# A change to a kernel

A Trainium2 kernel in Tile for eight cores. Each change is traced through the code before it is run; then its result is given, and at the end why.

## The inputs

From the reference program:

~~~python
kernel_name = 'mk_prb_d1_jaxref_r8_92d24f'
~~~

The reference program's inputs, by name, type and shape, before any split over the cores:

~~~text
L0_attn_x: bfloat16 [2, 1024, 128]
L0_attn_in_proj_w: bfloat16 [4, 384, 128]
L0_attn_in_proj_b: bfloat16 [4, 384]
L0_attn_out_proj_w: bfloat16 [4, 128, 128]
L0_attn_out_proj_b: bfloat16 [4, 128]
L0_attn_ffn1_w: bfloat16 [4, 512, 128]
L0_attn_ffn1_b: bfloat16 [4, 512]
L0_attn_ffn2_w: bfloat16 [4, 128, 512]
L0_attn_ffn2_b: bfloat16 [4, 128]
L0_attn_ln1_w: bfloat16 [4, 128]
L0_attn_ln1_b: bfloat16 [4, 128]
L0_attn_ln2_w: bfloat16 [4, 128]
L0_attn_ln2_b: bfloat16 [4, 128]
L0_attn_final_w: bfloat16 [128]
L0_attn_final_b: bfloat16 [128]
L0_ffn_router_w: bfloat16 [128, 8]
L0_ffn_router_b: bfloat16 [8]
L0_ffn_w1: bfloat16 [8, 128, 512]
L0_ffn_b1: bfloat16 [8, 512]
L0_ffn_w2: bfloat16 [8, 512, 128]
L0_ffn_b2: bfloat16 [8, 128]
~~~

## The kernel

This version passes the check below. Parts that the changes do not touch are left out, as marked.

~~~python
import contextlib
import math
import concourse.bass as bass
import concourse.tile as tile
from concourse import mybir
BF = mybir.dt.bfloat16
F32 = mybir.dt.float32
I32 = mybir.dt.int32
U32 = mybir.dt.uint32
ALU = mybir.AluOpType
ACT = mybir.ActivationFunctionType
ET = mybir.EngineType
L, D, H, F, T, NB, NE = 4, 128, 16, 512, 1024, 2, 8
EPS = 1e-5
MASKED = -30000.0
SHIFT = 48.0
DEN_LO, DEN_HI = 1e-29, 1e34
QS = 1.0 / math.sqrt(8.0)
SLOPES = [2.0 ** (-0.5 * (h + 1)) for h in range(H)]
GROUPS = [list(range(8))]
VW = 32
SLOTS = [(1,), (2, 7), (3, 6), (4, 5), (0,)]
EXPERTS = {0: [0, 1], 1: [2, 3], 2: [4, 5], 3: [6, 7]}
def nq(kb):
    return 128 - 16 * kb
def input_shard_spec():
    return {}
def kernel(tc, ins, outs):
# ... lines 29 to 38 left out
    ):
        rstack = contextlib.ExitStack()
        rp = rstack.enter_context(tc.sbuf_pool(name="recv", bufs=1))
        def misc(dt=F32, name="misc"):
            return ps_m.tile([128, 2048 // (4 if dt == F32 else 2)], dt, name=name, tag="misc")
        def edge(b, dt, name):
            if b == 1:
                return misc(dt, name)
            return ps_o.tile([128, 2048 // (4 if dt == F32 else 2)], dt, name=name, tag="o")
        pid_sp = nc.sync.partition_id()
        pid_v = nc.vector.partition_id()
        xin = cp.tile([128, NB, 128], BF, name="xin")
# ... lines 51 to 53 left out
        wi_n = cp.tile([128, L, 3, 128], BF, name="wi_n")
        nc.scalar.dma_start(out=wi_n[:, 0], in_=g["attn_in_proj_w"][0].rearrange("(c o) d -> o c d", c=3))
        vec_n = cp.tile([8, 128], BF, name="vec_n")
        nc.scalar.dma_start(out=vec_n[0:4, :], in_=g["attn_ln1_w"][:, :])
        nc.scalar.dma_start(out=vec_n[4:8, :], in_=g["attn_ln1_b"][:, :])
        pb_n = cp.tile([4, 384], BF, name="pb_n")
        nc.scalar.dma_start(out=pb_n[:], in_=g["attn_in_proj_b"][:, :])
        wo_n = cp.tile([128, L, 128], BF, name="wo_n")
        nc.sync.dma_start(out=wo_n[:], in_=g["attn_out_proj_w"][:, :, :].rearrange("l o i -> o l i"))
        vec2_n = cp.tile([56, 128], BF, name="vec2_n")
# ... lines 64 to 67 left out
        w1_n = cp.tile([128, L, 4, 128], BF, name="w1_n")
        w2_n = cp.tile([128, L, 512], BF, name="w2_n")
        nc.sync.dma_start(out=w1_n[:, 0], in_=g["attn_ffn1_w"][0].rearrange("(c f) d -> f c d", c=4))
        nc.sync.dma_start(out=w2_n[:, 0], in_=g["attn_ffn2_w"][0])
        bo_bc = cp.tile([128, L, 128], BF, name="bo_bc")
        nc.sync.dma_start(out=bo_bc[:], in_=g["attn_out_proj_b"][:, :].partition_broadcast(128))
        rw = cp.tile([128, NE], BF, name="rw")
        nc.sync.dma_start(out=rw[:], in_=g["ffn_router_w"][:, :])
        rb = cp.tile([128, NE], BF, name="rb")
        nc.sync.dma_start(out=rb[:], in_=g["ffn_router_b"][:].partition_broadcast(128))
        b2_bc = cp.tile([128, L, 128], BF, name="b2_bc")
        nc.sync.dma_start(out=b2_bc[:], in_=g["attn_ffn2_b"][:, :].partition_broadcast(128))
        mb2 = cp.tile([NE, 128], BF, name="mb2")
        nc.sync.dma_start(out=mb2[:], in_=g["ffn_b2"][:, :])
        fb = cp.tile([128, 128], BF, name="fb")
        nc.sync.dma_start(out=fb[:], in_=g["attn_final_b"][:].partition_broadcast(128))
        w1e = cp.tile([128, NE, 512], BF, name="w1e")
        w2e = cp.tile([128, NE, 4, 128], BF, name="w2e")
        def load_experts(es):
            for e in es:
                nc.sync.dma_start(out=w1e[:, e], in_=g["ffn_w1"][e])
                nc.sync.dma_start(out=w2e[:, e], in_=g["ffn_w2"][e].rearrange("(c f) d -> f c d", c=4))
        def load_layer(l):
            nc.sync.dma_start(out=wi_n[:, l], in_=g["attn_in_proj_w"][l].rearrange("(c o) d -> o c d", c=3))
            nc.sync.dma_start(out=w1_n[:, l], in_=g["attn_ffn1_w"][l].rearrange("(c f) d -> f c d", c=4))
            nc.sync.dma_start(out=w2_n[:, l], in_=g["attn_ffn2_w"][l])
# ... lines 94 to 99 left out
        fw = cp.tile([128, 128], BF, name="fw")
        nc.sync.dma_start(out=fw[:], in_=g["attn_final_w"][:].partition_broadcast(128))
        neg_half = cp.tile([128, 4], F32, name="neg_half")
        nc.gpsimd.memset(neg_half[:], -0.5)
        ident = cp.tile([128, 128], BF, name="ident")
        nc.gpsimd.memset(ident[:], 1.0)
        nc.gpsimd.affine_select(out=ident[:], in_=ident[:], compare_op=ALU.is_equal, fill=0.0,
                                base=0, pattern=[[-1, 128]], channel_multiplier=1)
        ctab = cp.tile([128, 8], F32, name="ctab")
        nc.gpsimd.iota(ctab[:], pattern=[[16, 8]], base=0, channel_multiplier=0,
                       allow_small_or_imprecise_dtypes=True)
        dist = cp.tile([128, 16], F32, name="dist")
        nc.gpsimd.iota(dist[:], pattern=[[1, 16]], base=0, channel_multiplier=-1,
                       allow_small_or_imprecise_dtypes=True)
        qpos = cp.tile([128, 8, 16], F32, name="qpos")
        nc.gpsimd.iota(qpos[:], pattern=[[128, 8], [1, 16]], base=0, channel_multiplier=0,
                       allow_small_or_imprecise_dtypes=True)
        hrow = cp.tile([128, 16], F32, name="hrow")
        nc.gpsimd.iota(hrow[:], pattern=[[1, 16]], base=0, channel_multiplier=0,
                       allow_small_or_imprecise_dtypes=True)
        pi = cp.tile([128, 1], I32, name="pi")
        nc.gpsimd.iota(pi[:], pattern=[[0, 1]], base=0, channel_multiplier=1)
        slopes = cp.tile([128, H], F32, name="slopes")
        for h in range(2):
            nc.gpsimd.memset(slopes[:, h:h + 1], SLOPES[h])
        for n in (2, 4, 8):
            nc.gpsimd.tensor_scalar(slopes[:, n:2 * n], slopes[:, 0:n], 2.0 ** (-n / 2), None, ALU.mult)
        kpos = cp.tile([128, 128], F32, name="kpos")
        nc.gpsimd.iota(kpos[:], pattern=[[1, 128]], base=0, channel_multiplier=0,
                       allow_small_or_imprecise_dtypes=True)
        kblk = cp.tile([128, 2, 8], F32, name="kblk")
        nc.gpsimd.iota(kblk[:], pattern=[[0, 2], [128, 8]], base=0, channel_multiplier=0,
                       allow_small_or_imprecise_dtypes=True)
        def ln_stats(x, tagp):
            st = wp.tile([128, 6], F32, name=f"st{tagp}", tag=f"st{tagp}")
            nc.vector.bn_stats(st[:], x)
            mv = wp.tile([128, 2], F32, name=f"mv{tagp}", tag=f"mv{tagp}")
            nc.vector.bn_aggr(mv[:], st[:])
            return mv
        def ln_apply(x, mv, out_t, tagp):
            ve = wp.tile([128, 1], F32, name=f"ve{tagp}", tag=f"ve{tagp}")
            nc.vector.tensor_scalar(ve[:], mv[:, 1:2], EPS, None, ALU.add)
            rs = wp.tile([128, 1], F32, name=f"rs{tagp}", tag=f"rs{tagp}")
            nc.gpsimd.tensor_tensor(rs[:], ve[:], neg_half[:, 0:1], ALU.pow)
            nc.vector.tensor_scalar(out_t, x, mv[:, 0:1], rs[:], ALU.subtract, ALU.mult)
        def ln(x, out_t, tagp):
            ln_apply(x, ln_stats(x, tagp), out_t, tagp)
        vecT = cp.tile([128, 20], F32, name="vecT")
        vecB = cp.tile([128, 8], BF, name="vecB")
        vec2T = cp.tile([128, 56], F32, name="vec2T")
        b1p = cp.tile([128, L, 512], BF, name="b1p")
        onesb = cp.tile([128, 128], BF, name="onesb")
        bob = cp.tile([128, L, 128], F32, name="bob")
        wiU = cp.tile([128, L, 384], BF, name="wiU")
        wiT = cp.tile([128, L, 384], BF, name="wiT")
        woT = cp.tile([128, L, 128], BF, name="woT")
        w1U = cp.tile([128, L, 512], BF, name="w1U")
        w2T = cp.tile([128, L, 4, 128], BF, name="w2T")
        bq = cp.tile([64, L, 2], F32, name="bq")
        lnq = cp.tile([128, L], F32, name="lnq")
        bv = cp.tile([128, L, 128], BF, name="bv")
        def prep_vec():
            p = misc(BF, "vecp")
            nc.tensor.transpose(p[:, 0:8], vec_n[:, :], ident[0:8, 0:8])
            nc.tensor.transpose(p[:, 8:12], pb_n[:, 256:384], ident[0:4, 0:4])
            for gp in range(2):
                nc.tensor.transpose(p[0:64, 12 + 4 * gp:16 + 4 * gp], pb_n[:, 64 * gp:64 * gp + 64], ident[0:4, 0:4])
            nc.vector.tensor_copy(vecT[:, 0:12], p[:, 0:12])
            nc.vector.tensor_copy(vecB[:], p[:, 0:8])
            nc.vector.tensor_scalar(lnq[:], vecT[:, 0:4], QS, None, ALU.mult)
            nc.vector.tensor_copy(vecT[0:64, 12:20], p[0:64, 12:20])
        def prep_vec2():
            p = misc(BF, "vec2p")
            nc.tensor.transpose(p[:, 0:56], vec2_n[:, :], ident[0:56, 0:56])
            nc.vector.tensor_copy(vec2T[:], p[:, 0:56])
        def prep_in(l):
            p = misc(BF, "wip")
            for c in range(3):
                nc.tensor.transpose(p[:, 128 * c:128 * c + 128], wi_n[:, l, c], ident[:])
            if l == 0:
                nc.scalar.copy(wiU[:, l], p[:, 0:384])
                nc.vector.tensor_scalar(wiT[:, l, 128:384], p[:, 128:384], vecT[:, l:l + 1], None, ALU.mult)
                nc.vector.tensor_scalar(wiT[:, l, 0:128], p[:, 0:128], lnq[:, l:l + 1], None, ALU.mult)
            else:
                nc.vector.tensor_copy(wiU[:, l], p[:, 0:384])
                nc.vector.tensor_scalar(wiT[:, l, 128:384], wiU[:, l, 128:384], vecT[:, l:l + 1], None, ALU.mult)
                nc.vector.tensor_scalar(wiT[:, l, 0:128], wiU[:, l, 0:128], lnq[:, l:l + 1], None, ALU.mult)
        def prep_inb(l):
            p2 = misc(F32, "wib")
            nc.tensor.matmul(p2[:, 0:1], wiU[:, l, 256:384], vecB[:, 4 + l:5 + l], start=True, stop=True)
            for gp in range(2):
                nc.tensor.matmul(p2[:, 1 + gp:2 + gp], wiU[:, l, 64 * gp:64 * gp + 128], vecB[:, 4 + l:5 + l],
                                 start=True, stop=True)
            for gp in range(2):
                nc.vector.tensor_scalar(bq[:, l, gp:gp + 1], p2[0:64, 1 + gp:2 + gp],
                                        vecT[0:64, 12 + 4 * gp + l:13 + 4 * gp + l], QS, ALU.add, ALU.mult)
            nc.vector.tensor_scalar(bv[:, l], vecT[:, 8 + l:9 + l].to_broadcast([128, 128]), p2[:, 0:1], None,
                                    ALU.add)
        def prep_o(l):
            p = misc(BF, "wop")
            nc.tensor.transpose(p[:, 0:128], wo_n[:, l], ident[:])
            nc.vector.tensor_copy(woT[:, l], p[:, 0:128])
        def prep_ob(l):
            p = misc(F32, "wob")
            nc.tensor.matmul(p[:, 0:128], bv[:, l], woT[:, l], start=True, stop=True)
            nc.vector.tensor_add(bob[:, l], p[:, 0:128], bo_bc[:, l])
        def prep_w1(l):
            p = misc(BF, "w1p")
            for c in range(4):
                nc.tensor.transpose(p[:, 128 * c:128 * c + 128], w1_n[:, l, c], ident[:])
            nc.vector.tensor_copy(w1U[:, l], p[:, 0:512])
        def prep_w2(l):
            p = misc(BF, "w2p")
            for c in range(4):
                nc.tensor.transpose(p[:, 128 * c:128 * c + 128], w2_n[:, l, 128 * c:128 * c + 128], ident[:])
            nc.vector.tensor_copy(w2T[:, l].rearrange("p a b -> p (a b)"), p[:, 0:512])
        def prep_w12(l):
            p = ps_s.tile([128, 2, 1024], BF, name="w12p", tag="s")
            for c in range(4):
                nc.tensor.transpose(p[:, 0, 128 * c:128 * c + 128], w1_n[:, l, c], ident[:])
            for c in range(4):
                nc.tensor.transpose(p[:, 1, 128 * c:128 * c + 128], w2_n[:, l, 128 * c:128 * c + 128], ident[:])
            for c in range(8):
                nc.tensor.transpose(p[:, c // 4, 512 + 128 * (c % 4):640 + 128 * (c % 4)], w1_n[:, l, c % 4], ident[:])
            nc.scalar.copy(w1U[:, l], p[:, 0, 0:512])
            nc.scalar.copy(w2T[:, l].rearrange("p a b -> p (a b)"), p[:, 1, 0:512])
        kr = [[rp.tile([128, 2048], BF, name=f"kr{l}{b}") for b in range(NB)] for l in range(L)]
        vr = [[rp.tile([128, 8 * 144 + VW], BF, name=f"vr{l}{b}") for b in range(NB)] for l in range(L)]
        vs = [rp.tile([128, 16, 9], BF, name=f"vs{b}") for b in range(NB)]
        fin = [rp.tile([64, 16, 128], BF, name=f"fin{b}") for b in range(NB)]
        flag_s = rp.tile([1, 16], BF, name="flag_s")
        flag_r = rp.tile([1, 8, 16], BF, name="flag_r")
        ones = cp.tile([128, 1], F32, name="ones")
        nc.gpsimd.memset(ones[:], 1.0)
        unsafe = cp.tile([1, 1], I32, name="unsafe")
        P = [rp.tile([128, 16, 128], BF, name=f"P{kb}") for kb in range(8)]
        shared = [t[0:64] for r in kr for t in r] + [t[:, 0:1152] for r in vr for t in r] + [t[:] for t in fin] + [flag_r[:]]
        with tc.collective(replica_groups=GROUPS, shared_outs=shared, sems=2 * L * NB + NB + 1) as cc:
            xres = [None, None]
            qexp = [None, None]
            xresb = [None, None]
            last_qe = [None, None]
            last_yT = [None, None]
            qes = [rp.tile([128, 16, 128], BF, name=f"qe{b}") for b in range(NB)]
            m8 = cp.tile([64, 8, 128], BF, name="m8")
            rec_all = rp.tile([128, L * NB, 16], F32, name="rec_all")
            def qkv_send(l, b, xh=None):
                if xh is None:
                    xh = wp.tile([128, 128], BF, name=f"xh{b}", tag=f"xh{b}")
                    ln(xres[b][:], xh[:], f"a{b}")
                    yield
                p = edge(b, BF, "xhTp")
                nc.tensor.transpose(p[:, 0:128], xh[:], ident[:])
                xT = wp.tile([128, 128], BF, name=f"xT{b}", tag=f"xT{b}")
                nc.vector.tensor_copy(xT[:], p[:, 0:128])
                yield
                p = edge(b, F32, "qkv")
                for gp in range(2):
                    nc.tensor.matmul(p[:, 128 * gp:128 * gp + 128], wiT[:, l, 128 + 64 * gp:256 + 64 * gp], xT[:],
                                     start=True, stop=True)
                nc.tensor.matmul(p[:, 256:384], xT[:], wiT[:, l, 256:384], start=True, stop=True)
                kT = wp.tile([64, 256], BF, name=f"kT{b}", tag=f"kT{b}")
                nc.vector.tensor_copy(kT[:].rearrange("p (j g k) -> p g k j", g=2, k=8),
                                      p[0:64, 0:256].rearrange("p (g k j) -> p g k j", g=2, k=8))
                ks, vsem = cc.sems[2 * (NB * l + b)], cc.sems[2 * (NB * l + b) + 1]
                cc.remote_dma_broadcast_einops(kr[l][b][0:64].rearrange("p (r f) -> p r f", r=8), kT[:],
                                               remote_sem=ks, repeat="R p f -> S p R f")
                p2 = edge(b, F32, "qp")
                for gp in range(2):
                    nc.tensor.matmul(p2[:, 128 * gp:128 * gp + 128], wiT[:, l, 64 * gp:64 * gp + 128], xT[:],
                                     start=True, stop=True)
                nc.vector.tensor_copy(vs[b][:, :, 0:8], p[:, 256:384].rearrange("p (h d) -> p h d", h=16))
                cc.remote_dma_broadcast_einops(vr[l][b][:, 0:1152].rearrange("p (k f) -> p k f", k=8), vs[b][:].rearrange("p h d -> p (h d)"),
                                               remote_sem=vsem, repeat="R (k j) f -> S (R j) k f", sizes={"k": 8})
                qT = wp.tile([64, 2, 128], BF, name=f"qT{b}", tag=f"qT{b}")
                qe = qes[b]
                nc.vector.tensor_tensor(qT[:], p2[0:64, 0:256].rearrange("p (g q) -> p g q", g=2),
                                        bq[:, l].unsqueeze(2).to_broadcast([64, 2, 128]), ALU.add)
                for gp in range(2):
                    last_qe[b] = nc.vector.tensor_tensor(qe[0:64, 8 * gp:8 * gp + 8], m8[:],
                                                         qT[:, gp].unsqueeze(1).to_broadcast([64, 8, 128]),
                                                         ALU.mult)
                qexp[b] = qe
                yield
            def bias_res(l, b):
                xb = wp.tile([128, 128], F32, name=f"xb{b}", tag=f"xb{b}")
                nc.gpsimd.tensor_add(xb[:], xres[b][:], bob[:, l])
                xresb[b] = xb
            sbuf_s = {}
            def warm(t, n, w=512):
                for _ in range(n):
                    nc.tensor.matmul(t[:, 0, 0:w], ident[:], w1e[:, 0, 0:w], start=True, stop=True)
            def scores(l, b, kbs, gp, s=None):
                if kbs == SLOTS[0] and gp == 0:
                    cc.wait_inc(cc.sems[2 * (NB * l + b)], 16, acquire=[kr[l][b][0:64]])
                if s is None:
                    s = ps_s.tile([128, 2, 512], F32, name="s", tag="s")
                off = 0
                for kb in kbs:
                    n = nq(kb)
                    for gi in range(2):
                        i = 2 * gp + gi
                        nc.tensor.matmul(s[:, gi, off:off + 4 * n].rearrange("p (h q) -> p h q", h=4),
                                         kr[l][b][:, 8 * gp + kb::16], qexp[b][:, 4 * i:4 * i + 4, 16 * kb:128],
                                         start=True, stop=(2 * gp + gi > 0))
                    if gp == 0:
                        nc.tensor.matmul(s[:, 0, off:off + 4 * n].rearrange("p (h q) -> p h q", h=4)[:, :, 0:16],
                                         ident[:], cmask[:], start=False, stop=True)
                    off += 4 * n
                sbuf_s[(b, kbs, gp)] = s
            def expo(b, kbs, gp):
                s = sbuf_s.pop((b, kbs, gp))
                off = 0
                for kb in kbs:
                    n = nq(kb)
                    pt = P[kb]
                    nc.scalar.activation(
                        pt[:, 8 * gp:8 * gp + 8, 16 * kb:128].rearrange("p (g h) q -> p g h q", g=2),
                        s[:, :, off:off + 4 * n].rearrange("p g (h q) -> p g h q", h=4), ACT.Exp)
                    off += 4 * n
                    h0 = 8 if gp else 4
                    pd = pt[:, h0:8 * gp + 8, 16 * kb:16 * kb + 16]
                    nc.vector.tensor_tensor(pd, pd, mmin[:].unsqueeze(1).to_broadcast([128, 8 * gp + 8 - h0, 16]),
                                            ALU.min)
            def av(l, b, kbs, gp, o):
                if kbs == SLOTS[0] and gp == 0:
                    cc.wait_inc(cc.sems[2 * (NB * l + b) + 1], 16, acquire=[vr[l][b][:, 0:1152]])
                for kb in kbs:
                    for h in range(8 * gp, 8 * gp + 8):
                        nc.tensor.matmul(o[:, VW * h:VW * h + VW], P[kb][:, h, :],
                                         vr[l][b][:, 144 * kb + 9 * h:144 * kb + 9 * h + VW],
                                         start=(kb == SLOTS[0][0] and h == 0), stop=(kb == SLOTS[-1][-1]), skip_group_check=True)
            def post1(l, b, o, res):
                ov = o[:, 0:16 * VW].rearrange("p (h d) -> p h d", d=VW)
                rec = rec_all[:, NB * l + b]
                den = wp.tile([128, 16], F32, name=f"den{b}", tag=f"den{b}")
                nc.vector.tensor_scalar(den[:], ov[:, :, 8], 1e-37, None, ALU.max)
                nc.vector.reciprocal(rec, den[:])
                at = wp.tile([128, 16, 8], BF, name=f"at{b}", tag=f"at{b}")
                nc.vector.tensor_tensor(at[:], ov[:, :, 0:8], rec.unsqueeze(2).to_broadcast([128, 16, 8]),
                                        ALU.mult)
                yield
                p = misc(BF, "aTp")
                nc.tensor.transpose(p[:, 0:128], at[:].rearrange("p h d -> p (h d)"), ident[:])
                aT = wp.tile([128, 128], BF, name=f"aT{b}", tag=f"aT{b}")
                nc.vector.tensor_copy(aT[:], p[:, 0:128])
                yield
                p = misc(F32, "yp")
                nc.tensor.matmul(p[:, 0:128], aT[:], woT[:, l], start=True, stop=True)
                x1 = wp.tile([128, 128], F32, name=f"x1{b}", tag=f"x1{b}")
                nc.vector.tensor_add(x1[:], p[:, 0:128], xresb[b][:])
                xh = wp.tile([128, 128], BF, name=f"yh{b}", tag=f"yh{b}")
                mv = ln_stats(x1[:], f"b{b}")
                yield
                ln_apply(x1[:], mv, xh[:], f"b{b}")
                yield
                hp = misc(F32, "hp")
                for c in range(4):
                    nc.tensor.matmul(hp[:, 128 * c:128 * c + 128], b1p[:, l, 128 * c:128 * c + 128], onesb[:],
                                     start=(c == 0), stop=False, skip_group_check=True)
                p = misc(BF, "yhTp")
                nc.tensor.transpose(p[:, 0:128], xh[:], ident[:])
                xT = wp.tile([128, 128], BF, name=f"yT{b}", tag=f"yT{b}")
                last_yT[b] = nc.vector.tensor_scalar(xT[:], p[:, 0:128], vec2T[:, 48 + l:49 + l], vec2T[:, 52 + l:53 + l],
                                        ALU.mult, ALU.add)
                yield
                for c in range(4):
                    nc.tensor.matmul(hp[:, 128 * c:128 * c + 128], w1U[:, l, 128 * c:128 * c + 128], xT[:],
                                     start=False, stop=(c == 3), skip_group_check=True)
                x1b = wp.tile([128, 128], F32, name=f"x1b{b}", tag=f"x1b{b}")
                nc.gpsimd.tensor_add(x1b[:], x1[:], b2_bc[:, l])
                res[b] = (x1b, hp)
                yield
            def post2(l, b, x1, hp, idle=None):
                gT = wp.tile([128, 512], BF, name=f"gT{b}", tag=f"gT{b}")
# ... lines 375 to 377 left out
                for c in range(4):
                    nc.tensor.matmul(p[:, 0:128], gT[:, 128 * c:128 * c + 128], w2T[:, l, c],
                                     start=(c == 0), stop=(c == 3))
                    if idle is not None and c < 3:
                        idle()
                x2 = wp.tile([128, 128], F32, name=f"x2{b}", tag=f"x2{b}")
                nc.vector.tensor_add(x2[:], p[:, 0:128], x1[:])
                xres[b] = x2
                if l + 1 < L:
                    yield from qkv_send(l + 1, b)
                    bias_res(l + 1, b)
                else:
                    yield from final(b)
            def final(b):
                mv = ln_stats(xres[b][:], f"f{b}")
                xc = wp.tile([128, 128], F32, name=f"xc{b}", tag=f"xc{b}")
                ve = wp.tile([128, 1], F32, name=f"vef{b}", tag=f"vef{b}")
                nc.vector.tensor_scalar(ve[:], mv[:, 1:2], EPS, None, ALU.add)
                rs = wp.tile([128, 1], F32, name=f"rsf{b}", tag=f"rsf{b}")
                nc.gpsimd.tensor_tensor(rs[:], ve[:], neg_half[:, 0:1], ALU.pow)
                nc.vector.scalar_tensor_tensor(xc[:], xres[b][:], mv[:, 0:1], fw[:], ALU.subtract, ALU.mult)
                yield
                xs = wp.tile([128, 128], BF, name=f"xs{b}", tag=f"xs{b}")
                nc.vector.scalar_tensor_tensor(xs[:], xc[:], rs[:], acc[b][:], ALU.mult, ALU.add)
                sem = cc.sems[2 * L * NB + b]
                cc.remote_dma_broadcast_einops(fin[b][:], xs[:], remote_sem=sem,
# ... lines 404 to 408 left out
            def check1():
                mm = wp.tile([128, 4], F32, name="mm", tag="mm")
                rv = rec_all[:].rearrange("p a h -> p (a h)")
                nc.vector.tensor_reduce(mm[:, 0:1], rv, mybir.AxisListType.X, ALU.max)
                nc.vector.tensor_reduce(mm[:, 1:2], rv, mybir.AxisListType.X, ALU.min)
                nc.vector.tensor_single_scalar(mm[:, 2:3], mm[:, 0:1], 1.0 / DEN_LO, ALU.is_le)
                nc.vector.tensor_single_scalar(mm[:, 3:4], mm[:, 1:2], 1.0 / DEN_HI, ALU.is_ge)
                ok = wp.tile([128, 1], F32, name="ok", tag="ok")
                nc.vector.tensor_mul(ok[:], mm[:, 2:3], mm[:, 3:4])
                return ok
            def check2(ok):
                p = misc(F32, "okp")
                nc.tensor.matmul(p[0:1, 0:1], ok[:], ones[:], start=True, stop=True)
                nc.vector.tensor_copy(flag_s[:], p[0:1, 0:1].to_broadcast([1, 16]))
                cc.remote_dma_broadcast_einops(flag_r[:], flag_s[:], remote_sem=cc.sems[2 * L * NB + NB],
                                               repeat="R p f -> S p R f")
            def check3():
                cc.wait_inc(cc.sems[2 * L * NB + NB], 16, acquire=[flag_r[:]])
                tot = wp.tile([1, 1], F32, name="tot", tag="tot")
                nc.vector.tensor_reduce(tot[:], flag_r[:, :, 0], mybir.AxisListType.X, ALU.add)
                nc.vector.tensor_single_scalar(unsafe[:], tot[:], 1024.0, ALU.is_lt)
            xn = [cp.tile([128, 128], F32, name=f"xn{b}") for b in range(NB)]
            acc = [cp.tile([128, 128], F32, name=f"acc{b}") for b in range(NB)]
            xnT = cp.tile([128, NB, 128], BF, name="xnT")
            xnTf = cp.tile([128, NB, 128], F32, name="xnTf")
            gates = [cp.tile([128, NE], F32, name=f"gate{b}") for b in range(NB)]
            startup = tc.manual_schedule(engines={ET.DVE})
            startup.__enter__()
            c16 = cp.tile([128, 1], F32, name="c16")
            nc.vector.tensor_copy(c16[:], ctab[:, bass.ds(pid_v, 1)])
            pf = cp.tile([128, 2], F32, name="pf")
            pj = cp.tile([128, 1], I32, name="pj")
# ... lines 441 to 443 left out
            m8s = cp.tile([64, 8], F32, name="m8s")
            nc.vector.tensor_scalar(m8s[:], hrow[0:64, 0:8], pf[0:64, 0:1], None, ALU.is_equal)
            cmask = cp.tile([128, 4, 16], BF, name="cmask")
            nc.vector.tensor_scalar(dist[:], dist[:], c16[:], 0.0, ALU.add, ALU.is_lt)
            nc.vector.tensor_scalar(cmask[:], dist[:].unsqueeze(1).to_broadcast([128, 4, 16]), MASKED, None, ALU.mult)
            mmin = cp.tile([128, 16], BF, name="mmin")
            nc.vector.tensor_scalar(mmin[:], dist[:], -3e38, 3e38, ALU.mult, ALU.add)
            e6 = cp.tile([128, 7], F32, name="e6")
            nc.vector.tensor_copy(e6[:, 0:6], ident[:, 64:70])
            nc.vector.tensor_scalar(e6[:, 6:7], e6[:, 5:6], -SHIFT, None, ALU.mult)
            sel = cp.tile([128, 6], F32, name="sel")
            nc.vector.tensor_add(sel[:, 0:3], e6[:, 0:6:2], e6[:, 1:6:2])
            nc.vector.tensor_add(sel[:, 3:5], e6[:, 0:2], e6[:, 2:4])
            nc.vector.tensor_scalar(kpos[:], kpos[:], sel[:, 0:1], sel[:, 2:3], ALU.mult, ALU.add)
            nc.vector.tensor_scalar(kblk[:], kblk[:], sel[:, 1:2], None, ALU.mult)
            nc.vector.tensor_scalar(qpos[:], qpos[:], c16[:], -1.0, ALU.add, ALU.add)
            qa = cp.tile([128, 128], BF, name="qa")
            nc.vector.tensor_scalar(qa[:], qpos[:].rearrange("p a b -> p (a b)"), e6[:, 4:5], 1.0, ALU.mult, ALU.add)
            shi = cp.tile([128, H], BF, name="shi")
            nc.gpsimd.tensor_copy(shi[:], slopes[:])
            smid = cp.tile([128, H], F32, name="smid")
            nc.gpsimd.tensor_sub(smid[:], slopes[:], shi[:])
            nc.gpsimd.tensor_scalar(e6[:, 5:6], e6[:, 4:5], -1.0, None, ALU.mult)
            taux = cp.tile([128, 3, H], F32, name="taux")
            nc.gpsimd.tensor_scalar(taux[:, 0], shi[:], sel[:, 3:4], None, ALU.mult)
            nc.gpsimd.tensor_scalar(taux[:, 1], smid[:], sel[:, 4:5], None, ALU.mult)
            nc.gpsimd.tensor_scalar(taux[:, 2], slopes[:], e6[:, 5:6], e6[:, 6:7], ALU.mult, ALU.add)
            nc.gpsimd.tensor_add(taux[:, 0], taux[:, 0], taux[:, 1])
            waux = cp.tile([128, H], BF, name="waux")
            nc.gpsimd.tensor_add(waux[:], taux[:, 0], taux[:, 2])
            wauxf = cp.tile([128, H], F32, name="wauxf")
            nc.gpsimd.tensor_copy(wauxf[:], waux[:])
            mvs = cp.tile([128, NB, 2], F32, name="mvs")
            vv = cp.tile([128, 2, NB], F32, name="vv")
            for b in range(NB):
                st = wp.tile([128, 6], F32, name="st0", tag="st0")
                nc.vector.bn_stats(st[:], xin[:, b])
                nc.vector.bn_aggr(mvs[:, b], st[:])
            nc.vector.tensor_scalar(vv[:, 0], mvs[:, :, 1], 1.0 + EPS, EPS * EPS, ALU.mult, ALU.add)
            nc.vector.tensor_scalar(vv[:, 1], mvs[:, :, 1], EPS, None, ALU.add)
            k00 = kr[0][0][64:128].rearrange("p (x g k) -> p x g k", g=2, k=8)
            def kaux(k):
                nc.scalar.activation(k00[:, :, :, k], kpos[64:128].unsqueeze(2).to_broadcast([64, 128, 2]),
                                     ACT.Identity, bias=kblk[64:128, 0, k:k + 1])
# ... lines 488 to 494 left out
            rss = cp.tile([128, 2, NB], F32, name="rss")
            for i in range(2):
                nc.gpsimd.tensor_tensor(rss[:, i], vv[:, i], neg_half[:, 0:2], ALU.pow)
            for b in range(NB):
                nc.gpsimd.memset(vs[b][:, :, 8], 1.0)
            for kb in range(1, 5):
                nc.gpsimd.memset(P[kb][:, :, 0:16 * kb], 0.0)
# ... lines 502 to 505 left out
            xh0 = [cp.tile([128, 128], BF, name=f"xh0{b}") for b in range(NB)]
# ... lines 507 to 510 left out
            for q in qkv0:
                next(q)
            prep_inb(0)
            for h in range(8):
                nc.scalar.activation(qes[0][64:128, h], qa[64:128], ACT.Copy, scale=wauxf[64:128, h:h + 1])
            next(qkv0[0])
            nc.vector.tensor_tensor(qes[0][64:128, 8:16], waux[64:128, 8:16].unsqueeze(2).to_broadcast([64, 8, 128]),
                                    qa[64:128].unsqueeze(1).to_broadcast([64, 8, 128]), ALU.mult)
            next(qkv0[1])
            nc.vector.tensor_copy(kr[0][1][64:128], kr[0][0][64:128])
            nc.vector.tensor_copy(qes[1][64:128], qes[0][64:128])
# ... lines 522 to 529 left out
            def gating(xf):
                p = misc(F32, "slp")
                nc.tensor.matmul(p[:, 0:NE], xf, rwf[:], start=True, stop=True)
                lg = wp.tile([128, NE], F32, name="slg", tag="slg")
                nc.vector.tensor_add(lg[:], p[:, 0:NE], rb[:])
                mx = wp.tile([128, 8], F32, name="smx", tag="smx")
                nc.vector.max(out=mx[:], in_=lg[:])
                ix = wp.tile([128, 8], U32, name="six", tag="six")
                nc.vector.max_index(out=ix[:], in_max=mx[:], in_values=lg[:])
                w = wp.tile([128, 8], F32, name="sgw", tag="sgw")
                nc.vector.tensor_copy(w[:, 0:2], ix[:, 0:2])
                nc.vector.tensor_sub(w[:, 2:3], mx[:, 1:2], mx[:, 0:1])
                nc.scalar.activation(w[:, 3:4], w[:, 2:3], ACT.Exp)
                nc.vector.tensor_scalar(w[:, 4:5], w[:, 3:4], 1.0, None, ALU.add)
                nc.vector.reciprocal(w[:, 5:6], w[:, 4:5])
                nc.vector.tensor_mul(w[:, 6:7], w[:, 5:6], w[:, 3:4])
                ga = wp.tile([128, 2, NE], F32, name="sga", tag="sga")
# ... lines 547 to 549 left out
                gs = wp.tile([128, NE], F32, name="sgg", tag="sgg")
                nc.vector.tensor_add(gs[:], ga[:, 0], ga[:, 1])
                return gs
            def router(b):
# ... lines 554 to 559 left out
                lg = wp.tile([128, NE], F32, name="lg", tag="lg")
                nc.vector.tensor_add(lg[:], p[:, 0:NE], rb[:])
                mx = wp.tile([128, 8], F32, name="mx", tag="mx")
                nc.vector.max(out=mx[:], in_=lg[:])
                ix = wp.tile([128, 8], U32, name="ix", tag="ix")
                nc.vector.max_index(out=ix[:], in_max=mx[:], in_values=lg[:])
                ixf = wp.tile([128, 2], F32, name="ixf", tag="ixf")
                nc.vector.tensor_copy(ixf[:], ix[:, 0:2])
                ee = wp.tile([128, 4], F32, name="ee", tag="ee")
                nc.vector.tensor_sub(ee[:, 0:1], mx[:, 1:2], mx[:, 0:1])
                return ixf, ee
            def router2(b, ixf, ee):
                nc.scalar.activation(ee[:, 1:2], ee[:, 0:1], ACT.Exp)
                nc.vector.tensor_scalar(ee[:, 2:3], ee[:, 1:2], 1.0, None, ALU.add)
                g2 = wp.tile([128, 2], F32, name="g2", tag="g2")
                nc.vector.reciprocal(g2[:, 0:1], ee[:, 2:3])
                nc.vector.tensor_mul(g2[:, 1:2], g2[:, 0:1], ee[:, 1:2])
                ga = wp.tile([128, NE], F32, name="ga", tag="ga")
                nc.vector.tensor_scalar(ga[:], hrow[:, 0:NE], ixf[:, 0:1], g2[:, 0:1], ALU.is_equal, ALU.mult)
                gb = wp.tile([128, NE], F32, name="gb", tag="gb")
                nc.vector.tensor_scalar(gb[:], hrow[:, 0:NE], ixf[:, 1:2], g2[:, 1:2], ALU.is_equal, ALU.mult)
                nc.vector.tensor_add(gates[b][:], ga[:], gb[:])
                gbf = wp.tile([128, NE], BF, name="gbf", tag="gbf")
# ... lines 583 to 585 left out
                gTs = wp.tile([NE, 128], BF, name="gTs", tag="gTs")
                nc.vector.tensor_copy(gTs[:], p[0:NE, 0:128])
                return gTs
            def router3(b, gTs):
                xfb = wp.tile([128, 128], F32, name="xfb", tag="xfb")
                nc.gpsimd.tensor_add(xfb[:], xin[:, b], fb[:])
                p = misc(F32, "gb2")
                nc.tensor.matmul(p[:, 0:128], gTs[:], mb2[:], start=True, stop=True)
                nc.vector.tensor_add(acc[b][:], p[:, 0:128], xfb[:])
            identf = cp.tile([128, 128], F32, name="identf")
            nc.gpsimd.tensor_copy(identf[:], ident[:])
            rwf = cp.tile([128, NE], F32, name="rwf")
            nc.gpsimd.tensor_copy(rwf[:], rw[:])
            def expert1(e):
                hp = ps_s.tile([128, 2, 512], F32, name="mh", tag="s")
                for c in range(4):
                    o = hp[:, c // 2, 256 * (c % 2):256 * (c % 2) + 256]
                    nc.tensor.matmul(o, w1e[:, e, 128 * c:128 * c + 128], xnT[:].rearrange("p a b -> p (a b)"),
                                     start=True, stop=True)
                return hp
            def expert2(e, hp):
                gt = wp.tile([128, 4, NB, 128], BF, name="gt", tag="gt")
                for c in range(4):
                    nc.scalar.activation(gt[:, c].rearrange("p b t -> p (b t)"),
                                         hp[:, c // 2, 256 * (c % 2):256 * (c % 2) + 256], ACT.Gelu,
                                         bias=vec2T[:, 16 + 4 * e + c:17 + 4 * e + c])
                return gt
            def expert3(e, gt, bs=range(NB), after=None, last=False):
                p = ps_s.tile([128, 512], F32, name="mo", tag="s") if last else misc(F32, "mo")
                for b in bs:
                    for c in range(4):
                        nc.tensor.matmul(p[:, 128 * b:128 * b + 128], gt[:, c, b], w2e[:, e, c],
                                         start=(c == 0), stop=(c == 3))
                with tc.issue_after(after.ins) if after is not None else contextlib.nullcontext():
                    for b in bs:
                        nc.vector.scalar_tensor_tensor(acc[b][:], p[:, 128 * b:128 * b + 128], gates[b][:, e:e + 1],
                                                       acc[b][:], ALU.mult, ALU.add)
            rt = {}
            side = {}
            def prep_b1():
                nc.gpsimd.memset(b1p[:], 0.0)
                nc.gpsimd.memset(onesb[:], 1.0)
                nc.sync.dma_start(out=b1p[0:1], in_=g["attn_ffn1_b"].rearrange("(o l) f -> o l f", o=1))
            def at_slot(l, i, f):
                side.setdefault((l, i), []).append(f)
# ... lines 631 to 638 left out
            for l in range(L - 1):
                for f, i in zip([prep_in, prep_inb, prep_o, prep_ob],
                                [12, 14, 16, 18] if l == 0 else [6, 8, 9, 10]):
                    at_slot(l, i, lambda f=f, l=l: f(l + 1))
            units = [(b, kbs, gp) for b in range(NB) for kbs in SLOTS for gp in range(2)]
            LAG = 2
            NU = len(units)
            late = None
            wt = None
            gts = []
            for l in range(L):
                es = EXPERTS[l]
                o = [ps_o.tile([128, 512], F32, name="o", tag="o") for _ in range(NB)]
                res = [None, None]
                for i in range(2):
                    scores(l, *units[i], s=wt if i == 0 else None)
                p0 = None
                for i in range(NU):
                    b, kbs, gp = units[i]
                    expo(b, kbs, gp)
                    if i + 2 < NU:
                        scores(l, *units[i + 2])
                    if late is not None and i in (0, 1, 2, 3):
                        next(late, None)
                    if gts and i in (4, 5):
                        expert3(*gts[0], bs=[i - 4])
                        if i == 5:
                            gts.pop()
                    if i >= LAG:
                        av(l, *units[i - LAG], o[units[i - LAG][0]])
                    for f in side.get((l, i), []):
                        f()
                    if i == 9 + LAG:
                        p0 = post1(l, 0, o[0], res)
                    if p0 is not None and i in (11, 12, 13, 14, 16, 17):
                        next(p0)
                c0 = post2(l, 0, *res[0])
                next(c0)
                for i in range(NU - LAG, NU):
                    av(l, *units[i], o[units[i][0]])
                hps = [expert1(es[0])]
                p1 = post1(l, 1, o[1], res)
                next(p1)
                gts = [(es[0], expert2(es[0], hps[0]))]
                next(p1)
                next(c0)
                next(p1)
                hps.append(expert1(es[1]))
                gts.append((es[1], expert2(es[1], hps[1])))
                wt = None
                if l + 1 < L:
                    prep_w12(l + 1)
                    wt = ps_s.tile([128, 2, 512], F32, name="s", tag="s")
                next(p1)
                if l + 1 < L:
                    next(c0)
                else:
                    expert3(*gts.pop(0), last=True)
                next(p1)
                if l + 1 < L:
                    next(c0)
                else:
                    expert3(*gts.pop(0), after=last_yT[1], last=True)
                next(p1, None)
                late = post2(l, 1, *res[1], idle=(lambda: warm(wt, 1, 256)) if l + 1 < L else None)
                next(late)
                if l + 1 < L:
                    expert3(*gts.pop(0), after=last_qe[0])
                else:
                    next(c0)
                    with tc.issue_after(last_yT[1].ins):
                        ok = check1()
                    check2(ok)
                next(late)
                next(c0, None)
            check3()
            for _ in late:
                pass
        def sq(ap):
            return ap.rearrange("p a d -> p (a d)")
        def row_stats(x):
            st = wp.tile([128, 6], F32, name="sst", tag="sst")
            nc.vector.bn_stats(st[:], x)
            mv = wp.tile([128, 3], F32, name="smv", tag="smv")
            nc.vector.bn_aggr(mv[:, 0:2], st[:])
            nc.vector.tensor_scalar(mv[:, 2:3], mv[:, 1:2], EPS, None, ALU.add)
            nc.gpsimd.tensor_tensor(mv[:, 2:3], mv[:, 2:3], neg_half[:, 0:1], ALU.pow)
            return mv
        def norm(x, o):
            mv = row_stats(x)
            nc.vector.tensor_scalar(o, x, mv[:, 0:1], mv[:, 2:3], ALU.subtract, ALU.mult)
        def transposed(x, o):
            p = misc(BF, "stp")
            nc.tensor.transpose(p[:, 0:128], x, ident[:])
            nc.vector.tensor_copy(o, p[:, 0:128])
        def safe_path(sp):
            NT = NB * 8
            xr = sp.tile([128, NT, 128], BF, name="xr")
            for b in range(NB):
                nc.sync.dma_start(out=xr[:, 8 * b:8 * b + 8], in_=g["attn_x"][b].rearrange("(i p) d -> p i d", p=128))
            pbt = sp.tile([128, L], F32, name="pbt")
# ... lines 740 to 742 left out
            X = sp.tile([128, NT, 128], F32, name="X")
            A = sp.tile([128, NT, 128], F32, name="A")
            xT = sp.tile([128, NT, 128], BF, name="xTs")
            at = sp.tile([128, NT, 128], BF, name="ats")
            dd = sp.tile([128, 1920], F32, name="dd")
# ... lines 748 to 751 left out
            nsl = sp.tile([128, H], F32, name="nsl")
            nc.vector.tensor_scalar(nsl[:], slopes[:], -1.0, None, ALU.mult)
            hm = sp.tile([128, H], F32, name="hm")
            nc.vector.tensor_scalar(hm[:], hrow[:], pf[:, 0:1], None, ALU.is_equal)
            with tc.For_i(0, NT, 1) as t:
# ... lines 757 to 759 left out
                xn1 = wp.tile([128, 128], F32, name="sx1", tag="sx1")
# ... lines 761 to 764 left out
                xf = wp.tile([128, 128], F32, name="sxf", tag="sxf")
                nc.vector.tensor_copy(xf[:], p[:, 0:128])
                xb = wp.tile([128, 128], BF, name="sxb", tag="sxb")
                nc.vector.tensor_copy(xb[:], xf[:])
                ga = gating(xf[:])
                gbf = wp.tile([128, NE], BF, name="sgb", tag="sgb")
# ... lines 771 to 773 left out
                gs = wp.tile([NE, 128], BF, name="sgs", tag="sgs")
# ... lines 775 to 779 left out
                for e in range(NE):
                    hp = misc(F32, "shp")
                    gt = wp.tile([128, 512], BF, name="sgt", tag="sgt")
# ... lines 783 to 787 left out
                    for c in range(4):
                        nc.tensor.matmul(p[:, 0:128], gt[:, 128 * c:128 * c + 128], w2e[:, e, c],
                                         start=(c == 0), stop=(c == 3))
                    nc.vector.scalar_tensor_tensor(at_, p[:, 0:128], ga[:, e:e + 1], at_, ALU.mult, ALU.add)
            for l in range(L):
                with tc.For_i(0, NT, 1) as t:
                    xh = wp.tile([128, 128], BF, name="sxh", tag="sxh")
                    norm(sq(X[:, bass.ds(t, 1)]), xh[:])
                    transposed(xh[:], sq(xT[:, bass.ds(t, 1)]))
                p = misc(F32, "sqb")
                nc.tensor.matmul(p[:, 0:1], wiU[:, l, 0:128], vecB[:, 4 + l:5 + l], start=True, stop=True)
                bqf = wp.tile([128, 1], F32, name="bqf", tag="bqf")
                nc.vector.tensor_scalar(bqf[:], p[:, 0:1], pbt[:, l:l + 1], QS, ALU.add, ALU.mult)
                for b in range(NB):
                    kT = sp.tile([128, 1024], BF, name="skT", tag="skT")
                    qT = sp.tile([128, 1024], BF, name="sqT", tag="sqT")
                    V = sp.tile([128, 8, 128], BF, name="sV", tag="sV")
                    for i in range(2):
                        xs = xT[:, 8 * b + 4 * i:8 * b + 4 * i + 4].rearrange("p a d -> p (a d)")
                        p = misc(F32, "skp")
                        nc.tensor.matmul(p[:], wiT[:, l, 128:256], xs, start=True, stop=True)
                        nc.vector.tensor_copy(kT[:, 512 * i:512 * i + 512], p[:])
                        p = misc(F32, "sqp")
                        nc.tensor.matmul(p[:], wiT[:, l, 0:128], xs, start=True, stop=True)
                        nc.vector.tensor_scalar(qT[:, 512 * i:512 * i + 512], p[:], bqf[:], None, ALU.add)
                    for kb in range(8):
                        p = misc(F32, "svp")
                        nc.tensor.matmul(p[:, 0:128], xT[:, 8 * b + kb], wiT[:, l, 256:384], start=True, stop=True)
                        nc.vector.tensor_copy(V[:, kb], p[:, 0:128])
                    with tc.For_i(0, H, 1) as h:
                        qm = sp.tile([128, 1024], BF, name="sqm", tag="sqm")
                        nc.vector.tensor_scalar(qm[:], qT[:], hm[:, bass.ds(h, 1)], None, ALU.mult)
                        vh = wp.tile([128, 8, 8], BF, name="svh", tag="svh")
                        nc.vector.tensor_copy(vh[:], V[:, :, bass.ds(h * 8, 8)])
                        for qt in range(8):
                            nk = 128 * (qt + 1)
                            s = ps_s.tile([128, 1024], F32, name="ss", tag="s")
# ... lines 825 to 828 left out
                            sb = sp.tile([128, 1024], F32, name="ssb", tag="ssb")
                            nc.vector.scalar_tensor_tensor(sb[:, 0:nk], dd[:, 896 - 128 * qt:896 - 128 * qt + nk],
                                                           nsl[:, bass.ds(h, 1)], s[:, 0:nk], ALU.mult, ALU.add)
                            sm = wp.tile([128, 4], F32, name="ssm", tag="ssm")
                            nc.vector.tensor_reduce(sm[:, 0:1], sb[:, 0:nk], mybir.AxisListType.X, ALU.max)
                            nc.vector.tensor_scalar(sm[:, 1:2], sm[:, 0:1], -1.0, None, ALU.mult)
                            pp = sp.tile([128, 1024], BF, name="spp", tag="spp")
                            nc.scalar.activation(pp[:, 0:nk], sb[:, 0:nk], ACT.Exp, bias=sm[:, 1:2],
                                                 accum_out=sm[:, 2:3])
                            nc.vector.reciprocal(sm[:, 3:4], sm[:, 2:3])
                            pT = sp.tile([128, 1024], BF, name="spT", tag="spT")
                            p = misc(BF, "sptp")
# ... lines 841 to 844 left out
                            o = ps_o.tile([128, 512], F32, name="so", tag="o")
# ... lines 846 to 850 left out
                with tc.For_i(0, NT, 1) as t:
                    xt = sq(X[:, bass.ds(t, 1)])
                    aT = wp.tile([128, 128], BF, name="saT", tag="saT")
                    ac = wp.tile([128, 128], BF, name="sac", tag="sac")
# ... lines 855 to 860 left out
                    xh = wp.tile([128, 128], BF, name="syh", tag="sxh")
                    norm(xt, xh[:])
                    yT = wp.tile([128, 128], BF, name="syT", tag="syT")
                    transposed(xh[:], yT[:])
                    nc.vector.tensor_scalar(yT[:], yT[:], vec2T[:, 48 + l:49 + l], vec2T[:, 52 + l:53 + l],
                                            ALU.mult, ALU.add)
                    hp = misc(F32, "shp")
                    gt = wp.tile([128, 512], BF, name="sgt", tag="sgt")
# ... lines 869 to 878 left out
            with tc.For_i(0, NT, 1) as t:
                xt = sq(X[:, bass.ds(t, 1)])
                mv = row_stats(xt)
                nc.vector.tensor_scalar(xt, xt, mv[:, 0:1], mv[:, 2:3], ALU.subtract, ALU.mult)
                nc.vector.tensor_mul(xt, xt, fw[:])
                nc.vector.tensor_add(sq(xr[:, bass.ds(t, 1)]), xt, sq(A[:, bass.ds(t, 1)]))
# ... lines 885 to 892 left out
~~~

## The check

Each version is built for the chip and then run in the instruction-level simulator with its race detector on. The run must end, and the outputs must be finite and agree with the reference within bounds. A version can fail by a data race, a semaphore race, a deadlock, NaN or inf, wrong values, a read of memory that it has not written, or a refusal by the build. The simulator fills memory that was never written with NaN and refuses most reads of bytes that still belong to an earlier tile. Tile gives a tile its slot at its first write; tiles of one tag take their slots in the order in which the code first writes them, while other ready work may be reordered; a deadlock over slots is found when the kernel is built.

## Change 1, to the kernel above

~~~diff
--- before.py
+++ after.py
@@ -137,10 +137,8 @@
             nc.vector.bn_aggr(mv[:], st[:])
             return mv
         def ln_apply(x, mv, out_t, tagp):
-            ve = wp.tile([128, 1], F32, name=f"ve{tagp}", tag=f"ve{tagp}")
-            nc.vector.tensor_scalar(ve[:], mv[:, 1:2], EPS, None, ALU.add)
             rs = wp.tile([128, 1], F32, name=f"rs{tagp}", tag=f"rs{tagp}")
-            nc.gpsimd.tensor_tensor(rs[:], ve[:], neg_half[:, 0:1], ALU.pow)
+            nc.gpsimd.tensor_scalar(rs[:], mv[:, 1:2], EPS, -0.5, ALU.add, ALU.pow)
             nc.vector.tensor_scalar(out_t, x, mv[:, 0:1], rs[:], ALU.subtract, ALU.mult)
         def ln(x, out_t, tagp):
             ln_apply(x, ln_stats(x, tagp), out_t, tagp)
@@ -257,7 +255,6 @@
                 for gp in range(2):
                     nc.tensor.matmul(p[:, 128 * gp:128 * gp + 128], wiT[:, l, 128 + 64 * gp:256 + 64 * gp], xT[:],
                                      start=True, stop=True)
-                nc.tensor.matmul(p[:, 256:384], xT[:], wiT[:, l, 256:384], start=True, stop=True)
                 kT = wp.tile([64, 256], BF, name=f"kT{b}", tag=f"kT{b}")
                 nc.vector.tensor_copy(kT[:].rearrange("p (j g k) -> p g k j", g=2, k=8),
                                       p[0:64, 0:256].rearrange("p (g k j) -> p g k j", g=2, k=8))
@@ -268,7 +265,8 @@
                 for gp in range(2):
                     nc.tensor.matmul(p2[:, 128 * gp:128 * gp + 128], wiT[:, l, 64 * gp:64 * gp + 128], xT[:],
                                      start=True, stop=True)
-                nc.vector.tensor_copy(vs[b][:, :, 0:8], p[:, 256:384].rearrange("p (h d) -> p h d", h=16))
+                nc.tensor.matmul(p2[:, 256:384], xT[:], wiT[:, l, 256:384], start=True, stop=True)
+                nc.vector.tensor_copy(vs[b][:, :, 0:8], p2[:, 256:384].rearrange("p (h d) -> p h d", h=16))
                 cc.remote_dma_broadcast_einops(vr[l][b][:, 0:1152].rearrange("p (k f) -> p k f", k=8), vs[b][:].rearrange("p h d -> p (h d)"),
                                                remote_sem=vsem, repeat="R (k j) f -> S (R j) k f", sizes={"k": 8})
                 qT = wp.tile([64, 2, 128], BF, name=f"qT{b}", tag=f"qT{b}")
@@ -295,15 +293,16 @@
                 if s is None:
                     s = ps_s.tile([128, 2, 512], F32, name="s", tag="s")
                 off = 0
+                last = (b, kbs, gp) == units[-1]
                 for kb in kbs:
                     n = nq(kb)
                     for gi in range(2):
                         i = 2 * gp + gi
                         nc.tensor.matmul(s[:, gi, off:off + 4 * n].rearrange("p (h q) -> p h q", h=4),
                                          kr[l][b][:, 8 * gp + kb::16], qexp[b][:, 4 * i:4 * i + 4, 16 * kb:128],
-                                         start=True, stop=(2 * gp + gi > 0))
-                    if gp == 0:
-                        nc.tensor.matmul(s[:, 0, off:off + 4 * n].rearrange("p (h q) -> p h q", h=4)[:, :, 0:16],
+                                         start=True, stop=not (last or i == 0))
+                    for gi in range(2 if last else 1 - gp):
+                        nc.tensor.matmul(s[:, gi, off:off + 4 * n].rearrange("p (h q) -> p h q", h=4)[:, :, 0:16],
                                          ident[:], cmask[:], start=False, stop=True)
                     off += 4 * n
                 sbuf_s[(b, kbs, gp)] = s
@@ -317,6 +316,8 @@
                         pt[:, 8 * gp:8 * gp + 8, 16 * kb:128].rearrange("p (g h) q -> p g h q", g=2),
                         s[:, :, off:off + 4 * n].rearrange("p g (h q) -> p g h q", h=4), ACT.Exp)
                     off += 4 * n
+                    if (b, kbs, gp) == units[-1]:
+                        continue
                     h0 = 8 if gp else 4
                     pd = pt[:, h0:8 * gp + 8, 16 * kb:16 * kb + 16]
                     nc.vector.tensor_tensor(pd, pd, mmin[:].unsqueeze(1).to_broadcast([128, 8 * gp + 8 - h0, 16]),
@@ -332,9 +333,7 @@
             def post1(l, b, o, res):
                 ov = o[:, 0:16 * VW].rearrange("p (h d) -> p h d", d=VW)
                 rec = rec_all[:, NB * l + b]
-                den = wp.tile([128, 16], F32, name=f"den{b}", tag=f"den{b}")
-                nc.vector.tensor_scalar(den[:], ov[:, :, 8], 1e-37, None, ALU.max)
-                nc.vector.reciprocal(rec, den[:])
+                nc.vector.reciprocal(rec, ov[:, :, 8])
                 at = wp.tile([128, 16, 8], BF, name=f"at{b}", tag=f"at{b}")
                 nc.vector.tensor_tensor(at[:], ov[:, :, 0:8], rec.unsqueeze(2).to_broadcast([128, 16, 8]),
                                         ALU.mult)
@@ -708,8 +707,9 @@
                     next(c0)
                     with tc.issue_after(last_yT[1].ins):
                         ok = check1()
+                next(late)
+                if l + 1 == L:
                     check2(ok)
-                next(late)
                 next(c0, None)
             check3()
             for _ in late:
~~~

### Trace

1. The hunks in order.
 - H1, `ln_apply`: the DVE add into `ve` and the Pool `tensor_tensor` pow become one Pool `tensor_scalar` on `mv[:, 1:2]`, with EPS/add then -0.5/pow. Tags `ve{tagp}` vanish.
 - H2/H3, `qkv_send`: the V matmul moves from `p[:, 256:384]` to `p2[:, 256:384]`, and the copy into `vs[b]` follows it.
 - H4, `scores`: the last unit takes additive masks on both `gi` halves, with new `stop` values.
 - H5, `expo`: the last unit skips the `mmin` clamp.
 - H6, `post1`: `den` and its 1e-37 floor go; `reciprocal` reads PSUM.
 - H7, last layer: `check2(ok)` moves behind `next(late)`.

2. H1. Is the operand legal for Pool? `mv` is a `wp` tile in SBUF, [128,2] F32, written by `bn_aggr`; output `rs` is SBUF [128,1]. No PSUM is touched, which the Trainium skill forbids to GpSimd. Two-op immediate `tensor_scalar` already stands on Pool (`taux[:, 2]` with mult, add), and pow stands there in `tensor_tensor(... ALU.pow)`. The value is (var+EPS)^-0.5, as before. The reader, DVE `tensor_scalar(out_t, x, mv[:, 0:1], rs[:], ...)`, depends on `rs` through Tile's tracking. `mv` now has a Pool reader as well as a DVE one; its next reuse waits for both through the slot release. `ve` has no remaining user in `ln_apply`; `final` makes its own `vef`. `neg_half` is still read by `final` and `row_stats`.

3. H2/H3. `p2` is `edge(b, F32, "qp")`, [128,512] F32, 2048 bytes, one bank. Columns 0:128, 128:256 and now 256:384 are written by three single matmuls with `start=True, stop=True`. Does the third start destroy the Q columns? The skill's PSUM page says `first_mm` clears bits over the bank, not data, and none of the three groups accumulates later. All data survive.

4. Readers of `p2`: `vs[b][:, :, 0:8]` takes 256:384, 128 columns as 16×8; `qT` takes rows 0:64, columns 0:256. Both follow the V matmul, so no DVE read overlaps a PE write in that bank; Tile orders same-bank pairs. `p` keeps only `p[0:64, 0:256]`, read by `kT`, so it is released earlier. First-write order within the tag stays `xhTp`, `qkv`, `qp`, so no new slot cycle arises. Column 8 of `vs` still comes from the `memset(vs[b][:, :, 8], 1.0)`, and the broadcast after it is unchanged.

5. H4, names. `units` is assigned later in the same function, before the printed layer loop calls `scores`; a closure reads it at call time. `units[-1]` is (1, (0,), 1), and units are passed unpacked, so the tuple comparison is exact. An earlier call in a left-out line would be unseen; the printed calls are all after the assignment.

6. H4, ordinary trips. Unit (0,(1,),0): i=0 gives stop False, i=1 gives True; `range(1 - 0)` masks gi=0 only. This equals the old code. Unit (0,(2,7),1): i=2,3 give stop True; `range(0)` gives no mask. Equal again. For gp=0 with two key blocks, kb=2 finishes its mask before kb=7 issues a start, and uses other columns.

7. H4, last trip. kb=0, n=128, off=0. Matmuls go to `s[:, 0, 0:512]` and `s[:, 1, 0:512]`, each 512 F32, exactly one bank each. Both have start True, stop False. Then gi=0 and gi=1 get `ident @ cmask` with start False on query columns 0:16 of four heads, 64 columns. Are the bits set there? Each bank's own start matmul covered all 512 columns, and the second start clears bits only in the other bank. The mask therefore adds. The group closes with stop True. Shapes agree: output [128,4,16], `cmask` [128,4,16].

8. H5. Does skipping the clamp leave masked probabilities? The heads are i=2 (8..11) and i=3 (12..15), exactly the eight that `h0 = 8` clamped. `cmask` and `mmin` both derive from the same `dist` after `is_lt`: cmask is -30000 where dist is 1, mmin is 0 there. With kb=0, the clamped columns were `16*kb:16*kb+16` = 0:16, the same columns the mask hits. exp(about -30000) is 0, as already relied on for heads 0:4. Unmasked entries lose only a 3e38 ceiling, which mattered only if exp overflowed; small-slope heads shifted by -48 do not approach it on ordinary draws. The `continue` stands after `off += 4 * n`, so the offset is intact. `av` then reads P[0] after the ACT write, with Tile ordering that pair.

9. H6. Is `ov[:, :, 8]` legal and written? It is F32 PSUM, [128,16], step 32, read by DVE with one PSUM input; the old max read the same elements. `rec` is [128,16]. The last `av` unit precedes `post1` for b=1; for b=0, `post1` starts at i=11, when unit 9, the final b=0 unit, has been issued.

10. Could the denominator be 0, giving inf and then inf*0 = NaN? Every query at block kb row j keeps its own key, since only dist<0 positions are masked. The diagonal term is near exp(score-48), about 1e-21 for modest scores, well within F32 and bf16 range. `check1` accepts denominators down to 1e-29, so the floor at 1e-37 acts only on rows that would leave the fast path anyway. For ordinary normalised inputs it never acts; extreme draws remain a small risk.

11. H7. In the last layer `late` has had one `next`; post2's yield lines are partly left out. The second `next(late)` now precedes `check2`. `ok` is bound in the `else` branch when l+1 == L, the same condition as the new `if`. `okp` takes a `misc` slot after whatever `late` wrote; the printed reader of late's matmul result, the `x2` add, does not depend on `check2`, so its slot frees without `okp`.

12. Semaphores. The flag broadcast uses `cc.sems[2 * L * NB + NB]`, its own index, with one send and one wait of 16 in `check3()`, which still comes after it on every core. The `fin` sends use other indices. Could a wait precede the flag send in a cycle? The remainder of `c0` and of `late` still follows `check2`; the one newly earlier piece is late's matmul/stat step, and each core runs the same order. The tail of `final` is left out, but `next(c0, None)` keeps its place behind the send. This closes.

13. Forecast: no race, slot cycle or unwritten read was found. The riskiest new access is the unfloored reciprocal of PSUM column 8, closed by the diagonal key surviving `is_lt` with SHIFT 48. Next is the two-bank mask accumulation, closed by one start per bank. A pass is expected, with residual doubt on the Pool add/pow form.

Verdict before the run: it passes the check (chance of passing: 86 in 100).

### Result

The version was refused by the build.

~~~text
AssertionError: tensor_scalar on nc.gpsimd: op0=add and op1=pow must each be one of bypass, add, subtract, mult, max, min, is_equal, is_gt, is_ge, is_le, is_lt, the Pool engine's TENSOR_SCALAR op set (neuron-cc: NCC_IXCG966 "Instruction engine check failed (Pool)"; a bit-vector op pair is a Vector-engine-only form there, NCC_IBIR766). not_equal and the bit-vector ops run on nc.vector.tensor_scalar; divide, pow, mod and abs_max on neither engine's tensor_scalar
~~~

## Trying a fix

The build refuses a `tensor_scalar` on `nc.gpsimd` with op0=add and op1=pow, because pow is outside the Pool set that the message lists. Hunk H1 set this off in `ln_apply`: it folded the EPS add and the power -0.5 into one Pool instruction. The accepted kernel added EPS with a Vector `tensor_scalar`, then took the power with a Pool `tensor_tensor` whose exponent is `neg_half[:, 0:1]`. Pow as a `tensor_tensor` is therefore legal on Pool, as `final` and `row_stats` still show; neither has the slip. The message also denies pow to the Vector `tensor_scalar`, so moving the fused form there would not serve. A repair that keeps the power on Pool must split the operations. Doing both on Pool, in place in `rs`, keeps the Vector add and the `ve` tile removed.

~~~diff
--- before.py
+++ after.py
@@ -139,5 +139,6 @@
         def ln_apply(x, mv, out_t, tagp):
             rs = wp.tile([128, 1], F32, name=f"rs{tagp}", tag=f"rs{tagp}")
-            nc.gpsimd.tensor_scalar(rs[:], mv[:, 1:2], EPS, -0.5, ALU.add, ALU.pow)
+            nc.gpsimd.tensor_scalar(rs[:], mv[:, 1:2], EPS, None, ALU.add)
+            nc.gpsimd.tensor_tensor(rs[:], rs[:], neg_half[:, 0:1], ALU.pow)
             nc.vector.tensor_scalar(out_t, x, mv[:, 0:1], rs[:], ALU.subtract, ALU.mult)
         def ln(x, out_t, tagp):
~~~

Add alone is in the listed Pool set, and the in-place Pool pow has the form that `row_stats` already uses. Both instructions cover the same 128 partitions, and Tile tracks the dependency through `rs`, so no cross-core read arises and no tile is added. The main risk is a fault that the refusal hid: the unfloored reciprocal, the last unit's mask groups, or the moved `check2`. The code shows none of these failing, so a pass is likely. Chance of passing: 86 in 100.

The patched version passed the check.

The run confirms that splitting the power from the add clears the refusal, and the whole patched version passes; it was not run on a chip. The patch cures the fault for the check: the fused form is gone and the computed value is the same in form. It gives up the single Pool instruction, while `ve` and its Vector add stay removed. No run tested the unfloored reciprocal or the moved `check2` alone.

## Why change 1 failed

The rule that decides the case is the build's own, printed in its message: a Pool `tensor_scalar` accepts an op pair only when each op is in that instruction's set for that engine. The first traced call of `ln_apply` meets it, whatever the data, so no slot or semaphore plays a part. Before the change the lines were protected by the other instruction form, with the exponent read as a tensor operand.

On a chip. The build refuses this version, so no program exists and nothing reaches a chip.

The trace in hindsight. Step 2 went wrong. It closed legality with "Two-op immediate `tensor_scalar` already stands on Pool (`taux[:, 2]` with mult, add), and pow stands there in `tensor_tensor(... ALU.pow)`", joining two separate precedents into a form that neither shows. The `taux[:, 2]` line is also not an immediate form: its scalars are `e6[:, 5:6]` and `e6[:, 6:7]`.

The printed code gave a warning. Every printed inverse square root, in `ln_apply`, `final`, `row_stats` and the `rss` loop, first adds EPS or its variant on the DVE and then uses a Pool `tensor_tensor` pow. A tile, `neg_half`, exists only to hold the exponent -0.5. Every printed Pool `tensor_scalar` uses only mult and add. That pattern did not prove the rule, but it marked pow in `tensor_scalar` as unsupported by precedent.

Step 13 did keep "residual doubt on the Pool add/pow form", yet ranked it behind the reciprocal, which the patched version keeps.

To carry over. When a change fuses two instructions into a Pool `tensor_scalar`, check each op against that instruction's own op set on that engine: pow in a Pool `tensor_tensor` does not show that `tensor_scalar` takes it.
